# Re-timing of the attention kernel's per-batch side work: schedule tables, normalise slots and the sync queue's order

A Trainium2 kernel in raw Bass, reviewed for correctness before it was run.

## The reference

~~~python
import numpy as np
import jax
import jax.numpy as jnp
def _softmax(x, axis=-1):
    return jax.nn.softmax(x, axis=axis)
def _gelu(x):
    return jax.nn.gelu(x, approximate=True)
def _silu(x):
    return jax.nn.silu(x)
def _sigmoid(x):
    return jax.nn.sigmoid(x)
def _layernorm(x, axis=-1, eps=1e-05):
    m = jnp.mean(x, axis=axis, keepdims=True)
    v = jnp.var(x, axis=axis, keepdims=True)
    return (x - m) / jnp.sqrt(v + eps)
def _scatter_add(tgt, idx, src, axis=0):
    return tgt.at[idx].add(src)
def _segment_sum(src, seg, n):
    return jax.ops.segment_sum(src, seg, n)
kernel_name = 'mk_xattn_ffn_d1_seqx_r4_842b16'
def setup_inputs(seed: int=0):
    np.random.seed(seed)
    _w = jnp.asarray
    def _rec_inputs():
        import jax
        import jax.numpy as jnp
        _rk = jax.random.key(seed)
        x = -0.0002928 + 1 * jax.random.normal(jax.random.fold_in(_rk, 1), (8, 512, 256), jnp.float32)
        _lenS = 512 - jax.random.randint(jax.random.fold_in(_rk, 7), (8,), 0, max(1, 512 // 4) + 1, jnp.int32)
        _lenS2 = 512 - jax.random.randint(jax.random.fold_in(_rk, 8), (8,), 0, max(1, 512 // 4) + 1, jnp.int32)
        _ctx_1024P = jax.random.normal(jax.random.fold_in(_rk, 11), (8, 16, 256), jnp.float32)
        _ctx_1024c = jax.random.dirichlet(jax.random.fold_in(_rk, 511), 0.3 * jnp.ones((16,), jnp.float32), (8, 512))
        _ctx_1024t = jnp.einsum('bsk,bkd->bsd', _ctx_1024c, _ctx_1024P)
        _ctx_1024t = _ctx_1024t * jax.lax.rsqrt(jnp.mean(jnp.square(_ctx_1024t)) + 1e-12) * 0.953939
        ctx_1024 = -1.39393e-06 + 0.999914 * (_ctx_1024t + 0.3 * jax.random.normal(jax.random.fold_in(_rk, 611), (8, 512, 256), jnp.float32))
        return (x, ctx_1024)
    x, ctx_1024 = _rec_inputs()
    def _L0_xattn_setup():
        import jax, jax.numpy as jnp
        import numpy as np
        D_MODEL = 256
        NUM_HEADS = 16
        D_HEAD = D_MODEL // NUM_HEADS
        def _split_heads(x):
            B, L, _ = x.shape
            return x.reshape(B, L, NUM_HEADS, D_HEAD).transpose(0, 2, 1, 3)
        key = jax.random.key(seed)
        ks = jax.random.split(key, 10)
        B, L = (2, 512)
        s = 1.0 / np.sqrt(D_MODEL)
        inp = {'x_q': jax.random.normal(ks[0], (B, L, D_MODEL), jnp.float32), 'x_kv': jax.random.normal(ks[1], (B, L, D_MODEL), jnp.float32), 'wq': jax.random.normal(ks[2], (D_MODEL, D_MODEL), jnp.float32) * s, 'bq': jnp.zeros((D_MODEL,), jnp.float32), 'wk': jax.random.normal(ks[3], (D_MODEL, D_MODEL), jnp.float32) * s, 'bk': jnp.zeros((D_MODEL,), jnp.float32), 'wv': jax.random.normal(ks[4], (D_MODEL, D_MODEL), jnp.float32) * s, 'bv': jnp.zeros((D_MODEL,), jnp.float32), 'wo': jax.random.normal(ks[5], (D_MODEL, D_MODEL), jnp.float32) * s, 'bo': jnp.zeros((D_MODEL,), jnp.float32)}
        return inp
    _L0_xattn_all = _L0_xattn_setup()
    _L0_xattn_in = {k: v for k, v in _L0_xattn_all.items() if k in ('wq', 'bq', 'wk', 'bk', 'wv', 'bv', 'wo', 'bo')}
    del _L0_xattn_all
    def _L0_ffn_setup():
        import jax, jax.numpy as jnp
        import numpy as np
        B, S, D, H, E, K = (4, 512, 256, 512, 8, 2)
        TEMP = 5.0
        EPS = 1e-09
        key = jax.random.key(seed)
        k_x, k_wg, k_w1, k_w2 = jax.random.split(key, 4)
        scale = 0.02
        return {'x': jax.random.normal(k_x, (B, S, D), dtype=jnp.float32), 'Wg': jax.random.normal(k_wg, (D, E), dtype=jnp.float32) * scale, 'bg': jnp.zeros((E,), dtype=jnp.float32), 'W1': jax.random.normal(k_w1, (E, D, H), dtype=jnp.float32) * scale, 'b1': jnp.zeros((E, H), dtype=jnp.float32), 'W2': jax.random.normal(k_w2, (E, H, D), dtype=jnp.float32) * scale, 'b2': jnp.zeros((E, D), dtype=jnp.float32)}
    _L0_ffn_all = _L0_ffn_setup()
    _L0_ffn_in = {k: v for k, v in _L0_ffn_all.items() if k in ('Wg', 'bg', 'W1', 'b1', 'W2', 'b2')}
    del _L0_ffn_all
    return {'x': x, 'ctx_1024': ctx_1024, 'L0_xattn_wq': _L0_xattn_in['wq'], 'L0_xattn_bq': _L0_xattn_in['bq'], 'L0_xattn_wk': _L0_xattn_in['wk'], 'L0_xattn_bk': _L0_xattn_in['bk'], 'L0_xattn_wv': _L0_xattn_in['wv'], 'L0_xattn_bv': _L0_xattn_in['bv'], 'L0_xattn_wo': _L0_xattn_in['wo'], 'L0_xattn_bo': _L0_xattn_in['bo'], 'L0_ffn_Wg': _L0_ffn_in['Wg'], 'L0_ffn_bg': _L0_ffn_in['bg'], 'L0_ffn_W1': _L0_ffn_in['W1'], 'L0_ffn_b1': _L0_ffn_in['b1'], 'L0_ffn_W2': _L0_ffn_in['W2'], 'L0_ffn_b2': _L0_ffn_in['b2']}
def reference(x, ctx_1024, L0_xattn_wq, L0_xattn_bq, L0_xattn_wk, L0_xattn_bk, L0_xattn_wv, L0_xattn_bv, L0_xattn_wo, L0_xattn_bo, L0_ffn_Wg, L0_ffn_bg, L0_ffn_W1, L0_ffn_b1, L0_ffn_W2, L0_ffn_b2):
    import jax
    import jax.numpy as jnp
    def _L0_xattn_ref(x_q, x_kv, wq, bq, wk, bk, wv, bv, wo, bo):
        import jax, jax.numpy as jnp
        import numpy as np
        D_MODEL = 256
        NUM_HEADS = 16
        D_HEAD = D_MODEL // NUM_HEADS
        def _split_heads(x):
            B, L, _ = x.shape
            return x.reshape(B, L, NUM_HEADS, D_HEAD).transpose(0, 2, 1, 3)
        q = _split_heads(x_q @ wq.T + bq)
        k = _split_heads(x_kv @ wk.T + bk)
        v = _split_heads(x_kv @ wv.T + bv)
        scale = 1.0 / jnp.sqrt(jnp.asarray(D_HEAD, q.dtype))
        scores = jnp.einsum('bhqd,bhkd->bhqk', q, k) * scale
        attn = jax.nn.softmax(scores, axis=-1)
        out = jnp.einsum('bhqk,bhkd->bhqd', attn, v)
        B, H, Lq, Dh = out.shape
        out = out.transpose(0, 2, 1, 3).reshape(B, Lq, H * Dh)
        return out @ wo.T + bo
    def _L0_ffn_ref(x, Wg, bg, W1, b1, W2, b2):
        import jax, jax.numpy as jnp
        import numpy as np
        B, S, D, H, E, K = (4, 512, 256, 512, 8, 2)
        TEMP = 5.0
        EPS = 1e-09
        logits = jnp.einsum('bsd,de->bse', x, Wg) + bg
        probs = jax.nn.softmax(logits / TEMP, axis=-1)
        vals, idx = jax.lax.top_k(probs, K)
        onehot = jax.nn.one_hot(idx, E, dtype=x.dtype)
        mask = jnp.einsum('bske,bsk->bse', onehot, vals)
        gates = mask / (jnp.sum(mask, axis=-1, keepdims=True) + EPS)
        h = jax.nn.gelu(jnp.einsum('bsd,edh->besh', x, W1) + b1[None, :, None, :], approximate=False)
        out = jnp.einsum('besh,ehd->besd', h, W2) + b2[None, :, None, :]
        y = jnp.einsum('bse,besd->bsd', gates, out)
        return y
    x = x + _L0_xattn_ref(_layernorm(x, axis=-1), ctx_1024, L0_xattn_wq, L0_xattn_bq, L0_xattn_wk, L0_xattn_bk, L0_xattn_wv, L0_xattn_bv, L0_xattn_wo, L0_xattn_bo)
    x = x + _L0_ffn_ref(_layernorm(x, axis=-1), L0_ffn_Wg, L0_ffn_bg, L0_ffn_W1, L0_ffn_b1, L0_ffn_W2, L0_ffn_b2)
    return x
_drawn_inputs = setup_inputs
def setup_inputs(seed=0):
    import zlib
    import numpy as np
    out = dict(_drawn_inputs(seed))
    spreads = {'L0_xattn_bq': (0.0, 0.353),
     'L0_xattn_bk': (0.0, 0.8),
     'L0_xattn_bv': (0.0, 0.1),
     'L0_xattn_bo': (0.0, 0.1),
     'L0_ffn_bg': (0.0, 0.1),
     'L0_ffn_b1': (0.0, 0.515),
     'L0_ffn_b2': (0.0, 0.1)}
    factors = {}
    for name, (base, spread) in spreads.items():
        noise = np.random.default_rng([zlib.crc32(name.encode()), seed]).standard_normal(out[name].shape)
        drawn = base * np.exp(spread * noise) if base else spread * noise
        out[name] = jnp.asarray(drawn.astype(out[name].dtype))
    for name, factor in factors.items():
        out[name] = (out[name] * factor).astype(out[name].dtype)
    return out
~~~

## The kernel before

This version passed the check below.

Parts that the change does not touch are left out, as marked.

~~~python
from contextlib import ExitStack
import concourse.bass as bass
import concourse.mybir as mybir
from concourse.alu_op_type import AluOpType as ALU
ACT = mybir.ActivationFunctionType
AX = mybir.AxisListType
F32 = mybir.dt.float32
F32R = mybir.dt.float32r
BF16 = mybir.dt.bfloat16
I32 = mybir.dt.int32
P = 128
B, S, D = 8, 512, 256
H, DH = 16, 16
NT = S // P
DC = D // P
HPG = 4
NG = H // HPG
G = NG * B
HPF = P // DH
EPS = 1e-5
SCALE = DH ** -0.5
HALF = 64
PARTS = 3
ROW_M = 3 * DH
NP = NT * HPG // 2
RINGS = 3
PREP = {(0, 1): "K0a", (0, 2): "K0b", (0, 3): "Q0a", (1, 1): "Q0b", (2, 1): "Q1", (2, 3): "K1a", (2, 5): "K1b",
        (2, 7): "V0", (3, 1): "V1"}
NEXT = {(2, 4): "XT0", (2, 6): "XT1", (3, 4): "CT0", (3, 6): "CT1"}
FIRST = {(0, 1): "CT0", (0, 2): "CT1", (0, 3): "K0a", (0, 4): "XT0", (0, 5): "K0b", (0, 6): "XT1", (0, 7): "Q0a", (1, 1): "Q0b",
         (2, 1): "Q1", (2, 3): "K1a", (2, 5): "K1b", (2, 7): "V0", (3, 1): "V1"}
POST = {(0, 4): "OP0", (0, 5): "OP1", (0, 6): "OP2", (0, 7): "OP3",
        (3, 3): "XG0", (3, 5): "XG1", (3, 7): "LG"}
LATE = {(1, 3): "PX"}
LAST_POST = {(0, 4): "OP0", (0, 5): "OP1", (0, 6): "OP2", (0, 7): "OP3",
             (2, 5): "XG0", (2, 7): "XG1", (3, 1): "LG", (3, 6): "PX"}
LAST_LATE = {(1, 1): "PX"}
LN = {(0, 3): "stats0", (0, 5): "stats1", (0, 6): "sums"}
LN2 = {(1, 2): "stats0", (1, 5): "stats1", (1, 6): "sums"}
LAST_LN2 = {(1, 2): "stats0", (1, 4): "stats1", (1, 5): "sums"}
ROUTE = {(0, 1): "softmax", (0, 2): "first", (0, 4): "second", (0, 7): "gates"}
LAST_ROUTE = {(0, 1): "softmax", (0, 2): "first", (0, 3): "second", (0, 4): "gates"}
LAST_ROUTE_POST = {(3, 2): "softmax", (3, 3): "first", (3, 4): "second", (3, 5): "gates"}
SPLIT = {("K", 0): 0, ("Q", 0): 1, ("Q", 1): 2, ("K", 1): 3}
E, TOPK, HID = 8, 2, 512
HC = HID // P
TEMP, GATE_EPS = 5.0, 1e-9
TOKENS = B * S
CAP = TOKENS + P
ROWS = E * CAP + P
GATE0, TOKEN, ROW_W = D, D + E, D + E + 1
NO_TOKEN = 1 << 20
TILES = -(-(TOKENS * TOPK // P + E - 1) // 8) * 8
RING = 4
AHEAD = 8
def settle(eng, passed):
    eng.sem_inc(passed, 1)
class Chain:
    def __init__(self, eng, sem, length, n):
        self.eng, self.sem, self.length, self.base, self.k = eng, sem, length, length * n, 0
    def link(self, instruction):
        self.k += 1
        instruction.then_inc(self.sem, 1)
        self.eng.wait_ge(self.sem, self.base + self.k)
    def end(self):
        assert self.k == self.length, (self.k, self.length)
def units(i, g, p):
    u, out = NG * i + g, []
    if p == 0 and u + 1 < G:
        out.append(("MT", u + 1))
    last = i == B - 1
    for table, b in (((LAST_LATE if last else LATE), i - 2), ((LAST_POST if last else POST), i - 1),
                     ((FIRST if i == 0 else PREP), i + 1), (NEXT, i + 2)):
        if 0 <= b < B and (g, p) in table:
            out.append((table[g, p], b))
    return out
def st_op(u, p):
    return 2 * NP + 2 * (NP * u + p)
def mx_op(v, p):
    return NP * v + p if v < 2 else st_op(v - 2, p) + 1
def occupant(n):
    n -= RINGS
    while n >= 0:
        if n < 2 * NP:
            return "MX", n // NP, n % NP
        u, r = divmod(n - 2 * NP, 2 * NP)
        if r % 2 == 0:
            return "ST", u, r // 2
        if u + 2 < G:
            return "MX", u + 2, r // 2
        n -= RINGS
    return None
def build(nc, x, ctx_kv, wqT, bq, wkT, bk, wvT, bv, woT, bo, wg, bg, w1, b1, w2, b2, out):
    with ExitStack() as stack:
        def sb(name, shape, dt=F32):
            return stack.enter_context(nc.sbuf_tensor(name, shape, dt))
        def sem(name):
            return stack.enter_context(nc.semaphore(name))
        with ExitStack() as unsplit:
            x_all = unsplit.enter_context(nc.sbuf_tensor("x_all", [P, B * NT, D], F32))
            w1_sb = unsplit.enter_context(nc.sbuf_tensor("w1_sb", [P, E, DC, HID], F32))
        w2_lo = sb("w2_lo", [P, E, HC, D], F32R)
        w1_lo = sb("w1_lo", [P, E, DC, HID], F32R)
        wg_sb = sb("wg_sb", [P, DC, E])
        bg_sb = sb("bg_sb", [P, E])
        before = sb("before", [P, P], BF16)
        ones_bf = sb("ones_bf", [P, P], BF16)
        region = sb("region", [P, E])
        rank = sb("rank", [P, E])
        tile_no = sb("tile_no", [P, TILES])
        token = sb("token", [P, NT])
        pad = sb("pad", [P, ROW_W])
        xg = sb("xg", [P, NT, ROW_W])
        lg = sb("lg", [P, NT, E])
        ld = sb("ld", [P, NT, E])
        ex = sb("ex", [P, NT, E])
        pr = sb("pr", [P, NT, E])
        eq = sb("eq", [P, NT, E])
        sc = sb("sc", [P, NT, E])
        oh = [sb(f"oh{k}", [P, NT, E]) for k in range(TOPK)]
# ... lines 121 to 153 left out
        with ExitStack() as attention:
            def att(name, shape, dt=F32):
                return attention.enter_context(nc.sbuf_tensor(name, shape, dt))
# ... lines 157 to 204 left out
        ring = [stack.enter_context(nc.psum_tensor(f"ring{n}", [P, 2, S], F32)) for n in range(RINGS)]
        ps_pv = stack.enter_context(nc.psum_tensor("ps_pv", [P, S], F32))
        ps_x = stack.enter_context(nc.psum_tensor("ps_x", [P, S], F32))
# ... lines 208 to 211 left out
        q_dram = nc.dram_tensor("q_dram", (B, 2, PARTS * DH, 2, 2, 2, S), F32).ap()
        k_dram = nc.dram_tensor("k_dram", (B, 2, PARTS * DH, 2, 2, 2, S), F32).ap()
        xs_dram = nc.dram_tensor("xs_dram", (ROWS, ROW_W), F32).ap()
        x_tiles = x.rearrange("(n p) d -> p n d", p=P)
        kv_tiles = ctx_kv.rearrange("(n p) d -> p n d", p=P)
        out_tiles = out.rearrange("(n p) d -> p n d", p=P)
        names = ["XT0", "XT1", "CT0", "CT1", "K0a", "K0b", "Q0a", "Q0b", "Q1", "K1a", "K1b", "V0", "V1", "MT",
                 "OP0", "OP1", "OP2", "OP3", "XG0", "XG1", "LG", "PX", "CN"]
        full = {n: sem(f"full_{n}") for n in names}
        done = {n: sem(f"done_{n}") for n in names}
# ... lines 222 to 230 left out
        q_stored, k_stored = sem("q_stored"), sem("k_stored")
        stack_in = [sem(f"stack_in{g}") for g in range(NG)]
        m_in = [sem(f"m_in{g}") for g in range(NG)]
        v_in = sem("v_in")
        stats_done, rstd_done, xn_done = sem("stats_done"), sem("rstd_done"), sem("xn_done")
# ... lines 236 to 253 left out
        w2_last, w_hi_done, w_split, w1_hi_done = sem("w2_last"), sem("w_hi_done"), sem("w_split"), sem("w1_hi_done")
        need_done, need_chain = sem("need_done"), sem("need_chain")
        f_xt, f_xt_hi, f_xt_out = sem("f_xt"), sem("f_xt_hi"), sem("f_xt_out")
        f_h, f_h_out, f_gelu = sem("f_h"), sem("f_h_out"), sem("f_gelu")
        f_ht, f_ht_hi, f_ht_out = sem("f_ht"), sem("f_ht_hi"), sem("f_ht_out")
        f_y, f_y_out, f_scaled = sem("f_y"), sem("f_y_out"), sem("f_scaled")
        f_added = [sem(f"f_added{k}") for k in range(RING)]
        block = stack.enter_context(nc.Block())
        @block.sync
        def _(sp):
            def load_x(b):
                sp.dma_start(x_all[:, b * NT:(b + 1) * NT, :], x_tiles[:, b * NT:(b + 1) * NT, :]).then_inc(x_in[b], 16)
            def load_w1(e):
                sp.dma_start(w1_sb[:, bass.ds(e, 1)], w1[bass.ds(e, 1)].rearrange("e (c p) h -> p e c h", p=P)).then_inc(w1_in, 16)
            def load_kv(b):
                if b > 0:
                    sp.wait_ge(full["CT1"], b)
                sp.dma_start(kv[:], kv_tiles[:, b * NT:(b + 1) * NT, :]).then_inc(kv_in, 16)
            def load_stack(b, g):
                if b > 0:
                    sp.wait_ge(st_full, NP * (NG * (b - 1) + g + 1))
                    sp.wait_ge(max_full, NP * (NG * (b - 1) + g + 1))
                for dst, src, stored in ((k_st, k_dram, k_stored), (q_st, q_dram, q_stored)):
                    sp.wait_ge(stored, 16 * PARTS * (2 * b + g // 2 + 1))
                    settle(sp, passed_sp)
                    for h in range(2):
                        sp.dma_start(dst[HALF * h:HALF * h + ROW_M, 2 * g:2 * g + 2, :].bitcast(F32),
                                     src[bass.ds(b, 1), g // 2, :, g % 2, :, h, :].rearrange("o d r s -> (o d) r s")
                                     ).then_inc(stack_in[g], 16)
                        if dst is q_st and b > 0:
                            sp.dma_start(q_st[HALF * h + ROW_M:HALF * h + ROW_M + 1, 2 * g:2 * g + 2, :].bitcast(F32).rearrange("o r (c d) -> o (r c) d", d=D),
                                         pad[0:1, 0:D].unsqueeze(1).to_broadcast([1, 2 * S // D, D])).then_inc(stack_in[g], 16)
            def store_parts(kind, b, f):
                n, dram, order, stored = ((1, k_dram, (qk_hi, qk_lo, qk_hi), k_stored) if kind == "K" else
                                          (0, q_dram, (qk_hi, qk_hi, qk_lo), q_stored))
                sp.wait_ge(split_done, 8 * b + 2 * (SPLIT[kind, f] + 1))
                settle(sp, passed_sp)
                for part, src in enumerate(order):
                    sp.dma_start(dram[bass.ds(b, 1), f, part * DH:(part + 1) * DH].rearrange("o d g r h s -> (o d g r h) s"),
                                 src[:, n, :].bitcast(F32)).then_inc(stored, 16)
            def put_max(b, g):
                v = NG * b + g
                sp.wait_ge(done["MT"], v + 1)
                for j in range(HPG):
                    row = HALF * (j % 2) + ROW_M
                    sp.dma_start(q_st[row:row + 1, 2 * g + j // 2, :].bitcast(F32).rearrange("o (t q) -> o t q", q=P),
                                 mT[NT * j:NT * (j + 1), v % 2, :].bitcast(F32)).then_inc(m_in[g], 16)
            def put_o(u):
                b, g = divmod(u, NG)
                sp.wait_ge(o_out, u + 1)
                if b > 0 and g % 2 == 0:
                    sp.wait_ge(full["OP3"], b)
                for dst, part in ((numT, 0), (denT, DH)):
                    for j in range(HPG):
                        lo = HALF * (g % 2) + DH * j
                        sp.dma_start(dst[lo:lo + DH, g // 2, :], oT[2 * DH * j + part:2 * DH * j + part + DH, u % 2, :]).then_inc(o_in[u % 2], 16)
            def store_out(b):
                for t in range(NT):
                    sp.wait_ge(done[f"OP{t}"], b + 1)
                sp.dma_start(out_tiles[:, b * NT:(b + 1) * NT, :],
                             x_all[:, b * NT:(b + 1) * NT, :]).then_inc(out_done, 16)
            def load_w2(e, last=False):
                sp.wait_ge(out_done, 16 * (e + 1))
                sp.wait_ge(xg_done, NT * (e + 1))
                sp.dma_start(x_all[:, e * NT:(e + 1) * NT, :],
                             w2[bass.ds(e, 1)].rearrange("o (c p) d -> p (o c) d", p=P)).then_inc(w2_last if last else w2_in, 16)
            def body(i):
                if i + 2 < B:
                    load_kv(i + 2)
                if i + 3 < B:
                    load_x(i + 3)
                if i > 0:
                    load_stack(i, 3)
                put_max(i, 1)
                if i > 0:
                    put_o(NG * i - 1)
                if i + 1 < B:
                    store_parts("K", i + 1, 0)
                    store_parts("Q", i + 1, 0)
                put_max(i, 2)
                put_o(NG * i)
                if i + 1 < B:
                    load_stack(i + 1, 0)
                load_w1(i)
                if i + 1 < B:
                    load_stack(i + 1, 1)
                put_max(i, 3)
                put_o(NG * i + 1)
                if i > 0:
                    store_out(i - 1)
                if i + 1 < B:
                    store_parts("Q", i + 1, 1)
                    store_parts("K", i + 1, 1)
                    load_stack(i + 1, 2)
                    put_max(i + 1, 0)
                put_o(NG * i + 2)
                if i > 0:
                    load_w2(i - 1)
            load_kv(0)
            load_x(0)
            for w, src, bias, bsrc in ((wk_sb, wkT, bk_sb, bk), (wq_sb, wqT, bq_sb, bq)):
                sp.dma_start(w[:], src.rearrange("(c p) n -> p c n", p=P)).then_inc(qk_weights_in, 16)
                sp.dma_start(bias[:], bsrc.rearrange("(c p) -> p c", p=P), allow_slow_non_contiguous=True).then_inc(qk_weights_in, 16)
            for dst, src in ((wv_sb, wvT), (wo_sb, woT)):
                sp.dma_start(dst[:], src.rearrange("(c p) n -> p c n", p=P)).then_inc(weights_in, 16)
            sp.dma_start(wg_sb[:], wg.rearrange("(c p) e -> p c e", p=P)).then_inc(weights_in, 16)
            for dst, src in ((bg_sb, bg), (bv_sb, bv), (bo_sb, bo)):
                sp.dma_start(dst[:], src.partition_broadcast(P)).then_inc(weights_in, 16)
            sp.wait_ge(ones_set, 4)
            for h in range(2):
                row = HALF * h + ROW_M
                sp.dma_start(k_st[row:row + 1, :, :].bitcast(F32), oT[0:1, 0, :].unsqueeze(1).to_broadcast([1, H // 2, S])).then_inc(ones_in, 16)
            load_x(1)
            store_parts("K", 0, 0)
            store_parts("Q", 0, 0)
            load_stack(0, 0)
            load_stack(0, 1)
            load_kv(1)
            store_parts("Q", 0, 1)
            store_parts("K", 0, 1)
            load_stack(0, 2)
            load_stack(0, 3)
            put_max(0, 0)
            load_x(2)
            sp.wait_ge(pool_const, 11)
            sp.dma_start(xs_dram[E * CAP:, :], pad[:]).then_inc(dummy_in, 16)
            for i in range(B):
                body(i)
            put_o(G - 1)
            store_out(B - 1)
            load_w2(B - 1, last=True)
            sp.wait_ge(st_full, NP * G)
            sp.wait_ge(pv_done, NT * G)
            sp.dma_start(b1_sb[:], b1.rearrange("e h -> (e h)").partition_broadcast(P).rearrange("p (e h) -> p e h", e=E)).then_inc(b12_in, 16)
            sp.dma_start(b2_sb[:], b2.rearrange("e h -> (e h)").partition_broadcast(P).rearrange("p (e h) -> p e h", e=E)).then_inc(b12_in, 16)
            sp.wait_ge(pad_rows_done, 1)
            for e in range(E):
                row = sp.value_load(pad_rows[0:1, e:e + 1], min_val=0, max_val=ROWS - P)
                sp.dma_start(xs_dram[bass.ds(row, P), :], pad[:]).then_inc(padded, 16)
            sp.wait_ge(tab_done, 1)
            sp.wait_ge(dummy_in, 16)
            sp.wait_ge(scattered, 16 * TOPK * NT * B)
            sp.wait_ge(padded, 16 * E)
            def load_rows(j0, q=0, first=False):
                for k in range(AHEAD):
                    j = j0 + k
                    if not first:
                        sp.wait_ge(f_added[k % RING], 16 * (AHEAD // RING * (q - 1) + k // RING + 1))
                    row = sp.value_load(row_tab[0:1, bass.ds(j, 1)], min_val=0, max_val=ROWS - P)
                    sp.dma_start(xs[:, k, :], xs_dram[bass.ds(row, P), :]).then_inc(xs_in[k], 16)
            load_rows(0, first=True)
            with sp.Fori(1, TILES // AHEAD) as q:
                load_rows(q * AHEAD, q)
        @block.gpsimd
        def _(pool):
            nc.gpsimd.memset(oT[0:1, 0, :], 1.0).then_inc(ones_set, 1)
            nc.gpsimd.memset(pad[:], 0.0).then_inc(ones_set, 1)
            for st in (q_st, k_st):
                nc.gpsimd.memset(st[:].bitcast(F32), 0.0).then_inc(ones_set, 1)
            nc.gpsimd.memset(mhalf[:], -0.5).then_inc(pool_chain, 1)
            nc.gpsimd.memset(ident[:], 0.0).then_inc(pool_chain, 1)
            pool.wait_ge(pool_chain, 2)
            nc.gpsimd.affine_select(out=ident[:], in_=ident[:], compare_op=ALU.not_equal, fill=1.0, base=0,
                                    pattern=[[-1, P]], channel_multiplier=1).then_inc(ident_set, 1)
            nc.gpsimd.memset(v_aug[:], 0.0).then_inc(pool_chain, 1)
            pool.wait_ge(pool_chain, 3)
            nc.gpsimd.memset(v_aug[:, :, :, DH:2 * DH], 1.0).then_inc(pool_chain, 1)
            pool.wait_ge(pool_chain, 4)
            nc.gpsimd.memset(before[:], 1.0).then_inc(pool_const, 1)
            pool.wait_ge(pool_const, 1)
            nc.gpsimd.affine_select(out=before[:], in_=before[:], compare_op=ALU.is_gt, fill=0.0, base=0,
                                    pattern=[[1, P]], channel_multiplier=-1).then_inc(pool_const, 1)
            nc.gpsimd.memset(ones_bf[:], 1.0).then_inc(pool_const, 1)
            nc.gpsimd.memset(seen[:], 0.0).then_inc(pool_const, 1)
# ... lines 428 to 486 left out
            def place_v(b, g):
# ... lines 488 to 492 left out
                if b > 0:
                    pool.wait_ge(pv_done, NT * (NG * (b - 1) + g) + NT)
                settle(pool, passed_pool)
                heads = slice(HPG * DH * g, HPG * DH * (g + 1))
# ... lines 497 to 525 left out
            ln(1)
            for g in range(NG):
                place_v(0, g)
            add_bo(0)
# ... lines 530 to 558 left out
        def _(act):
# ... lines 560 to 562 left out
            def misc(name, b):
                kind = name[:2]
                act.wait_ge(full[name], b + 1)
                if kind == "XT" or kind == "CT":
                    if b > 0:
                        act.wait_ge(full["Q1" if kind == "XT" else "V1"], b)
                    dst = (xnT if kind == "XT" else kvT)[:, int(name[2]), :]
                    nc.scalar.copy(dst, ps_x[:]).then_inc(done[name], 1)
                elif name[0] == "V":
                    if b > 0:
                        act.wait_ge(v_in, NG * b)
                    nc.scalar.copy(v_flat[:, 2 * int(name[1]):2 * int(name[1]) + 2, :],
                                   ps_x[:].rearrange("p (t d) -> p t d", d=D)).then_inc(done[name], 1)
# ... lines 576 to 587 left out
                elif kind == "MT":
                    if b >= 2:
                        act.wait_ge(m_in[(b - 2) % NG], 64 * ((b - 2) // NG + 1))
                    nc.scalar.copy(mT[:, b % 2, :], ps_x[0:HPG * NT, 0:P]).then_inc(done["MT"], 1)
                elif kind == "XG":
# ... lines 593 to 605 left out
            def body(i):
                for g in range(NG):
                    u = NG * i + g
                    for p in range(NP):
                        kt, jp = divmod(p, 2)
# ... lines 611 to 619 left out
                        for name, b in units(i, g, p):
                            if name not in ("PX", "LG") and name[:2] != "OP":
                                misc(name, b)
                        if (g, p) == (3, 1) and i == B - 1:
                            route_exp(i - 1)
            for name in ("CT0", "CT1", "K0a", "K0b", "XT0", "XT1", "Q0a", "Q0b", "Q1", "K1a", "K1b", "V0", "V1"):
                misc(name, 0)
            misc("MT", 0)
# ... lines 628 to 675 left out
        def _(dve):
# ... lines 677 to 683 left out
            def ln(part, b):
                if part[:5] == "stats":
# ... lines 686 to 690 left out
                    last.then_inc(ln_chain, 1)
                elif part == "sums":
                    dve.wait_ge(ln_chain, 3 * b + 2)
                    if b > 0:
# ... lines 695 to 706 left out
            def normalise(b, c):
                u = NG * b + 2 * c + 1
                for w in (u - 1, u):
                    dve.wait_ge(o_in[w % 2], 16 * 2 * HPG * (w // 2 + 1))
# ... lines 711 to 713 left out
            def misc(name, b):
                if name == "LG":
                    route_logits(b)
                elif name == "PX":
                    route_rows(b)
                elif name[:2] == "OP":
# ... lines 720 to 724 left out
            def ln2(part, b):
                if part[:5] == "stats":
                    n = int(part[5])
                    dve.wait_ge(done["OP1" if n == 0 else "OP3"], b + 1)
                    dve.wait_ge(done["OP0" if n == 0 else "OP2"], b + 1)
                    settle(dve, passed_dve)
                    for t in (2 * n, 2 * n + 1):
# ... lines 732 to 775 left out
                if part == "softmax":
                    dve.wait_ge(exp_out, b + 1)
                    c = Chain(dve, soft_chain, 5, b)
                    c.link(v.tensor_reduce(esum[:], ex[:], AX.X, ALU.add))
                    c.link(v.reciprocal(erec[:], esum[:]))
                    c.link(v.tensor_tensor(pr[:], ex[:], over(erec[:]), ALU.mult))
                    largest(c, pr)
                    c.end()
                elif part == "first":
                    c = Chain(dve, first_chain, 4, b)
                    lowest(c, 0)
                    c.link(v.scalar_tensor_tensor(rest[:], oh[0][:], -2.0, pr[:], ALU.mult, ALU.add))
                    c.end()
                elif part == "second":
                    c = Chain(dve, second_chain, 5, b)
                    largest(c, rest)
                    lowest(c, 1)
                    c.end()
                    v.tensor_tensor(chosen[:], oh[0][:], oh[1][:], ALU.add).then_inc(chosen_done, 1)
                else:
                    route_gates(b)
            def route_gates(b):
                v = nc.vector
                c = Chain(dve, gg_chain, 2, b)
                c.link(v.scalar_tensor_tensor(gsum[:], top[0][:], GATE_EPS, top[1][:], ALU.add, ALU.add))
                c.link(v.reciprocal(grec[:], gsum[:]))
                dve.wait_ge(chosen_done, b + 1)
                v.tensor_tensor(gated[:], pr[:], chosen[:], ALU.mult).then_inc(gated_done, 1)
                dve.wait_ge(gated_done, b + 1)
                v.tensor_tensor(xg[:, :, GATE0:GATE0 + E], gated[:], over(grec[:]), ALU.mult).then_inc(gates_done, 1)
                c.end()
            def route_rows(b):
                v = nc.vector
                dve.wait_ge(full["PX"], b + 1)
                dve.wait_ge(gates_done, b + 1)
                v.tensor_tensor(row_of[:], ps_x[:, 0:NT * E].rearrange("p (t e) -> p t e", e=E), over_tiles(region[:]),
                                ALU.add).then_inc(done["PX"], 1)
                dve.wait_ge(done["PX"], b + 1)
                c = Chain(dve, gc_chain, 6, b)
                for k in range(TOPK):
                    c.link(v.tensor_tensor(row_k[:], row_of[:], oh[k][:], ALU.mult))
                    with nc.allow_low_precision(reason="integers below 2**24"):
                        c.link(v.tensor_reduce(rows[:, k, :], row_k[:], AX.X, ALU.add))
                c.link(v.tensor_reduce(batch_n[:], chosen[:].rearrange("p t e -> p e t"), AX.X, ALU.add))
                c.link(v.tensor_tensor(seen[:], seen[:], batch_n[:], ALU.add))
                c.end()
                dve.sem_inc(rows_done, 1)
            def split_first(kind, f):
                n, k = 1 if kind == "K" else 0, 2 * SPLIT[kind, f]
                for part in (("",) if (kind, f) == ("Q", 1) else ("a", "b")):
                    dve.wait_ge(done[f"{kind}{f}{part}"], 1)
                if f:
                    dve.wait_ge((q_stored, k_stored)[n], 16 * PARTS)
                nc.vector.tensor_copy(qk_hi[:, n, :], qk32[:, n, :]).then_inc(split_done, 1)
                dve.wait_ge(split_done, k + 1)
                nc.vector.tensor_tensor(qk_lo[:, n, :], qk32[:, n, :], qk_hi[:, n, :].bitcast(F32),
                                        ALU.subtract).then_inc(split_done, 1)
            def high_w1(e):
                dve.wait_ge(w1_in, 16 * E)
                dve.wait_ge(v_in, NG * B)
                dve.wait_ge(q_stored, 16 * PARTS * 2 * B)
                dve.wait_ge(k_stored, 16 * PARTS * 2 * B)
                nc.vector.tensor_copy(w1_hi[:, e], w1_sb[:, e]).then_inc(w1_hi_done, 1)
            def low_w1(e):
                dve.wait_ge(w1_hi_done, e + 1)
                nc.vector.tensor_tensor(w1_lo[:, e], w1_sb[:, e], w1_hi[:, e].bitcast(F32),
                                        ALU.subtract).then_inc(w_split, 1)
            def body(i):
                last = i == B - 1
                for g in range(NG):
                    u = NG * i + g
                    for p in range(NP):
                        if last and g >= 2:
                            e, low = divmod(NP * (g - 2) + p, 2)
                            if low:
                                low_w1(e)
                            else:
                                high_w1(e)
                        if u + 2 < G:
                            reduce_max(u + 2, p)
                        if i > 0 and (g, p) == (0, 3):
                            normalise(i - 1, 1)
                        if (g, p) == (2, 4):
                            normalise(i, 0)
                        for name, b in units(i, g, p):
                            if name in ("PX", "LG") or name[:2] == "OP":
                                misc(name, b)
                        if i + 2 < B and (g, p) in LN:
                            ln(LN[g, p], i + 2)
                        if i > 0 and (g, p) in (LAST_LN2 if last else LN2):
                            ln2((LAST_LN2 if last else LN2)[g, p], i - 1)
                        if i > 1 and (g, p) in (LAST_ROUTE if last else ROUTE):
                            route((LAST_ROUTE if last else ROUTE)[g, p], i - 2)
                        if last and (g, p) in LAST_ROUTE_POST:
                            route(LAST_ROUTE_POST[g, p], i - 1)
            for part in ("stats0", "stats1", "sums"):
                ln(part, 0)
            apply_first()
            for part in ("stats0", "stats1", "sums"):
                ln(part, 1)
            for kind, f in SPLIT:
                split_first(kind, f)
            for v in range(2):
                for p in range(NP):
                    reduce_max(v, p)
            for i in range(B):
                body(i)
            normalise(B - 1, 1)
            for name, b in (("OP0", B - 1), ("OP1", B - 1), ("OP2", B - 1), ("OP3", B - 1)):
                misc(name, b)
            for part in ("stats0", "stats1", "sums"):
                ln2(part, B - 1)
            apply_last(B - 1)
            def low_w2(e):
                dve.wait_ge(w_hi_done, e + 1)
                x = x_all[:, e * NT:(e + 1) * NT, :]
                nc.vector.tensor_tensor(w2_lo[:, e], x, w2_hi[:, e].bitcast(F32), ALU.subtract).then_inc(w_split, 1)
            for e in range(E // 2):
                low_w2(e)
            route_logits(B - 1)
            for part in ROUTE.values():
                route(part, B - 1)
            route_rows(B - 1)
            v = nc.vector
            dve.wait_ge(full["CN"], 1)
            c = Chain(dve, tab_chain, 15, 0)
            c.link(v.tensor_copy(counts[:], ps_x[:, 0:E]))
            c.link(v.tensor_tensor(ends[:], counts[:], region[:], ALU.add))
            v.tensor_copy(pad_rows[:], ends[:]).then_inc(pad_rows_done, 1)
            c.link(v.tensor_scalar(n_up[:], counts[:], float(P - 1), None, ALU.add))
            c.link(v.tensor_scalar(n_sh[:], n_up[:], P.bit_length() - 1, None, ALU.arith_shift_right))
            c.link(v.tensor_copy(n_tiles[:], n_sh[:]))
            dve.wait_ge(pad_rows_done, 1)
            c.link(v.tensor_tensor_scan(ends[:], ones_e[:], n_tiles[:], 0.0, ALU.mult, ALU.add))
            tiles = tile_no[:].unsqueeze(2).to_broadcast([P, TILES, E])
            c.link(v.tensor_tensor(past[:], tiles, ends[:].unsqueeze(1).to_broadcast([P, TILES, E]), ALU.is_ge))
            c.link(v.tensor_tensor(past_n[:], past[:], n_tiles[:].unsqueeze(1).to_broadcast([P, TILES, E]), ALU.mult))
            c.link(v.tensor_reduce(e_of[:], past[:], AX.X, ALU.add))
            c.link(v.tensor_reduce(first_of[:], past_n[:], AX.X, ALU.add))
            c.link(v.tensor_scalar(e_tab[:], e_of[:], float(E - 1), None, ALU.min))
            c.link(v.tensor_scalar(live[:], e_of[:], float(E), float(P), ALU.is_lt, ALU.mult))
            for r in range(RING):
                v.tensor_scalar(need_up[:, :, r], first_of[:], float(RING - 1 - r), None, ALU.add).then_inc(need_chain, 1)
            dve.wait_ge(need_chain, RING)
            c.link(v.tensor_tensor(first_of[:], tile_no[:], first_of[:], ALU.subtract))
            c.link(v.tensor_tensor(first_of[:], first_of[:], live[:], ALU.mult))
            c.link(v.scalar_tensor_tensor(row_tab[:], e_of[:], float(CAP), first_of[:], ALU.mult, ALU.add))
            assert c.k == 15, c.k
            dve.sem_inc(tab_done, 1)
            v.tensor_scalar(need_sh[:], need_up[:], RING.bit_length() - 1, None, ALU.arith_shift_right).then_inc(need_chain, 1)
            dve.wait_ge(need_chain, RING + 1)
            v.tensor_scalar(need[:], need_sh[:], 1.0, 16.0, ALU.max, ALU.mult).then_inc(need_done, 1)
            for e in range(E // 2, E):
                low_w2(e)
            dve.wait_ge(b12_in, 32)
            def expert_of(j):
                return dve.value_load(e_tab[0:1, bass.ds(j, 1)], min_val=0, max_val=E - 1)
            def low_xt(j, k):
                dve.wait_ge(f_xt_hi, j + 1)
                v.tensor_tensor(xsT_lo[:, k % 2], ps_xt[k % 2][:, 0:DC * P].rearrange("p (c t) -> p c t", t=P),
                                xsT_hi[:, k % 2].bitcast(F32), ALU.subtract).then_inc(f_xt_out, 1)
            def low_ht(j, k):
                dve.wait_ge(f_ht_hi, j + 1)
# ... lines 939 to 982 left out
        def _(pe):
# ... lines 984 to 994 left out
            def score(v, p):
                b, g = divmod(v, NG)
                kt, jp = divmod(p, 2)
                if p == 0:
# ... lines 999 to 1005 left out
            def score_t(u, p):
                b, g = divmod(u, NG)
                kt, jp = divmod(p, 2)
                if p == 0:
# ... lines 1010 to 1016 left out
            def pv(u, kt):
                b, g = divmod(u, NG)
                pe.wait_ge(exp_done, NP * u + 2 * (kt + 1))
                if kt == 0:
                    if u > 0:
                        pe.wait_ge(o_out, u)
                    pe.wait_ge(v_in, NG * b + g + 1)
                for j in range(HPG):
                    mm = nc.tensor.matmul(ps_pv[2 * DH * j:2 * DH * (j + 1), :], v_aug[:, kt, HPG * g + j, :],
                                          probs[:, kt, j, :], start=(kt == 0), stop=(kt == NT - 1))
                mm.then_inc(pv_done, 1)
            def misc(name, b):
# ... lines 1029 to 1071 left out
                elif name == "LG":
# ... lines 1073 to 1079 left out
                    mm.then_inc(full[name], 1)
                elif name == "PX":
                    claim(name, b + 1)
                    pe.wait_ge(chosen_done, b + 1)
# ... lines 1084 to 1092 left out
            def body(i):
                for g in range(NG):
                    u = NG * i + g
                    for p in range(NP):
                        score_t(u, p)
# ... lines 1098 to 1105 left out
            pe.wait_ge(ident_set, 1)
            for name in ("CT0", "CT1", "K0a", "K0b", "XT0", "XT1", "Q0a", "Q0b", "Q1", "K1a", "K1b", "V0", "V1"):
                if name == "K0a":
                    pe.wait_ge(qk_weights_in, 16 * 4)
                if name == "V0":
# ... lines 1111 to 1120 left out
            pv(G - 1, NT - 1)
            for name in ("OP0", "OP1", "OP2", "OP3", "XG0", "XG1", "LG", "PX", "CN"):
                misc(name, B - 1)
            pe.wait_ge(tab_done, 1)
# ... lines 1125 to 1187 left out
INPUTS = ["x", "ctx_1024", "L0_xattn_wq", "L0_xattn_bq", "L0_xattn_wk", "L0_xattn_bk", "L0_xattn_wv", "L0_xattn_bv",
          "L0_xattn_wo", "L0_xattn_bo", "L0_ffn_Wg", "L0_ffn_bg", "L0_ffn_W1", "L0_ffn_b1", "L0_ffn_W2", "L0_ffn_b2"]
def kernel(**inputs):
# ... lines 1191 to 1195 left out
    for name in INPUTS:
# ... lines 1197 to 1204 left out
        args.append(nc.dram_tensor(f"in_{name}", a.shape, mybir.dt.from_np(a.dtype), kind="ExternalInput").ap())
    out = nc.dram_tensor("out_0", (TOKENS, D), F32, kind="ExternalOutput").ap()
# ... lines 1207 to 1210 left out
~~~

## The change

The change spreads the side work of each batch more evenly over the 32 steps of the attention loop. The next batch's first K and Q projections finish inside group 0, and the previous batch's output projection moves to group 1 with its second layer norm after it. The row placement of the batch before that moves forward into group 0. The two `normalise` slots and the `put_o` transfers move later to match, so that neither the vector engine nor the sync queue waits on attention outputs that are not yet ready.

~~~diff
--- before.py
+++ after.py
@@ -23,22 +23,22 @@
 PARTS = 3
 ROW_M = 3 * DH
 NP = NT * HPG // 2
 RINGS = 3
-PREP = {(0, 1): "K0a", (0, 2): "K0b", (0, 3): "Q0a", (1, 1): "Q0b", (2, 1): "Q1", (2, 3): "K1a", (2, 5): "K1b",
+PREP = {(0, 1): "K0a", (0, 3): "K0b", (0, 5): "Q0a", (0, 7): "Q0b", (2, 1): "Q1", (2, 3): "K1a", (2, 5): "K1b",
         (2, 7): "V0", (3, 1): "V1"}
 NEXT = {(2, 4): "XT0", (2, 6): "XT1", (3, 4): "CT0", (3, 6): "CT1"}
 FIRST = {(0, 1): "CT0", (0, 2): "CT1", (0, 3): "K0a", (0, 4): "XT0", (0, 5): "K0b", (0, 6): "XT1", (0, 7): "Q0a", (1, 1): "Q0b",
          (2, 1): "Q1", (2, 3): "K1a", (2, 5): "K1b", (2, 7): "V0", (3, 1): "V1"}
-POST = {(0, 4): "OP0", (0, 5): "OP1", (0, 6): "OP2", (0, 7): "OP3",
+POST = {(1, 1): "OP0", (1, 3): "OP1", (1, 4): "OP2", (1, 5): "OP3",
         (3, 3): "XG0", (3, 5): "XG1", (3, 7): "LG"}
-LATE = {(1, 3): "PX"}
-LAST_POST = {(0, 4): "OP0", (0, 5): "OP1", (0, 6): "OP2", (0, 7): "OP3",
+LATE = {(0, 6): "PX"}
+LAST_POST = {(1, 1): "OP0", (1, 3): "OP1", (1, 4): "OP2", (1, 5): "OP3",
              (2, 5): "XG0", (2, 7): "XG1", (3, 1): "LG", (3, 6): "PX"}
-LAST_LATE = {(1, 1): "PX"}
+LAST_LATE = {(0, 7): "PX"}
 LN = {(0, 3): "stats0", (0, 5): "stats1", (0, 6): "sums"}
-LN2 = {(1, 2): "stats0", (1, 5): "stats1", (1, 6): "sums"}
-LAST_LN2 = {(1, 2): "stats0", (1, 4): "stats1", (1, 5): "sums"}
+LN2 = {(1, 5): "stats0", (2, 0): "stats1", (2, 1): "sums"}
+LAST_LN2 = {(1, 4): "stats0", (1, 6): "stats1", (1, 7): "sums"}
 ROUTE = {(0, 1): "softmax", (0, 2): "first", (0, 4): "second", (0, 7): "gates"}
 LAST_ROUTE = {(0, 1): "softmax", (0, 2): "first", (0, 3): "second", (0, 4): "gates"}
 LAST_ROUTE_POST = {(3, 2): "softmax", (3, 3): "first", (3, 4): "second", (3, 5): "gates"}
 SPLIT = {("K", 0): 0, ("Q", 0): 1, ("Q", 1): 2, ("K", 1): 3}
@@ -330,21 +330,22 @@
                 if i + 1 < B:
                     store_parts("K", i + 1, 0)
                     store_parts("Q", i + 1, 0)
                 put_max(i, 2)
-                put_o(NG * i)
                 if i + 1 < B:
                     load_stack(i + 1, 0)
                 load_w1(i)
                 if i + 1 < B:
                     load_stack(i + 1, 1)
                 put_max(i, 3)
-                put_o(NG * i + 1)
+                put_o(NG * i)
                 if i > 0:
                     store_out(i - 1)
                 if i + 1 < B:
                     store_parts("Q", i + 1, 1)
                     store_parts("K", i + 1, 1)
+                put_o(NG * i + 1)
+                if i + 1 < B:
                     load_stack(i + 1, 2)
                     put_max(i + 1, 0)
                 put_o(NG * i + 2)
                 if i > 0:
@@ -852,11 +853,11 @@
                             else:
                                 high_w1(e)
                         if u + 2 < G:
                             reduce_max(u + 2, p)
-                        if i > 0 and (g, p) == (0, 3):
+                        if i > 0 and (g, p) == (0, 7):
                             normalise(i - 1, 1)
-                        if (g, p) == (2, 4):
+                        if (g, p) == (3, 4):
                             normalise(i, 0)
                         for name, b in units(i, g, p):
                             if name in ("PX", "LG") or name[:2] == "OP":
                                 misc(name, b)
~~~

## The check

The check is the build for the chip, then a run in the instruction-level simulator with its race detector on. The run must end, and the outputs must be finite and agree with the reference within bounds. The ways it can end:

A. it passes
B. a data race: two accesses to the same memory (SBUF, PSUM or DRAM) that nothing orders, a PSUM bank conflict among them
C. a semaphore race: a wait that different increments can meet, or an increment or clear that is not ordered with a wait and can change what the wait sees
D. deadlock or hang: instructions wait on each other for ever, whether the build finds the cycle, the simulator stops, or the run times out
E. NaN or inf turns up in an output or on the way
F. wrong values: finite, but they differ from the reference by more than the check allows
G. a read of memory that was never written or still holds another tile's data, or an access out of bounds
H. the build refuses the kernel: no space, an operand or instruction that the hardware rules do not allow, or a check of the builder such as low-precision accumulation
I. the chip stops the program with an error

## The review, before the run

The tensor, scalar and vector engines walk `units(i, g, p)` in the same order. The hazards are therefore waits whose producer now stands later in the same in-order stream, and shared buffers whose protection relied on the old position.

**Row placement against gates (least trusted place).** `LATE` now holds `(0, 6): "PX"` for batch i-2. `ROUTE` is unchanged: softmax (0,1), first (0,2), second (0,4), gates (0,7), also for batch i-2.
- On the vector engine, PX runs `route_rows(b)`, which waits on `full["PX"]` and then on `dve.wait_ge(gates_done, b + 1)`.
- The increment of `gates_done` shown in the code is the final `xg` multiply in `route_gates(b)`, on the same vector queue, once per batch.
- The first trip with both is i = 2, b = 0. At (0,4) "second" raises `chosen_done` to 1, so PE can run PX and raise `full["PX"]`.
- At (0,6) the vector engine waits for `gates_done >= 1` while the count is 0. The increment is emitted at (0,7), behind the wait.
- The old slot (1,3) came after (0,7). The last trip is also sound: `LAST_ROUTE` puts gates at (0,4) and `LAST_LATE` puts PX at (0,7). Trips 2 to 6 use the inverted pair.

Once the vector queue stops, `done["PX"]` never rises, so `ps_x` is never released. `reduce_max` stops too, and PE, ACT and SP run out of work. Nothing outside the vector queue is shown to supply the missing count.

**Before trip 2.** The other moves need checking in case one fails earlier.
- `put_o(4i)` now follows `put_max(i, 3)`, which needs MT of unit 4i+3, made at p = 0 of unit 4i+2. The `oT` slot is next needed by the output of unit 4i+2. The trailing `pv(G - 1, NT - 1)` indicates that this output is finished during the following unit. No cycle.
- `put_o(4i+1)` follows the K1 store, fed by K1b at (2,5). Its slot is next needed by unit 4i+3. No cycle.
- `normalise(i, 0)` at (3,4) needs `o_in` for units 4i and 4i+1. Both transfers are issued before `load_stack(i + 1, 2)`, which itself needs unit 4i+2's scores and the Q1 and K1 stores ahead of it in the queue. Safe.
- `normalise(i - 1, 1)` at (0,7) needs `put_o(4i - 1)`, issued after `put_max(i, 1)`, which needs MT from p = 0 of unit 4i. Safe, and before OP0 at (1,1).
- `numT`/`denT` reuse: `put_o` with even g waits for `full["OP3"] >= b`. OP3 is now at (1,5), while `put_o(4i)` is reached only after unit 4i+2 has begun. `put_o(4i+1)` follows that wait in the same queue. Ordered.
- `store_out(i - 1)` waits on all four OP counts, which rise at (1,1) to (1,5). Safe.
- `ln2`: stats0 at (1,5) follows OP1 at (1,3). Stats1 at (2,0) follows OP3 at (1,5). Sums at (2,1) precede XG0 at (3,3). The last-trip table has the same order.
- `PREP` keeps the order K0a, K0b, Q0a, Q0b, Q1, K1a, K1b. `split_done` thresholds and store order therefore still match.

**PSUM.** `ps_x` occupants are claimed in table order, and no name is dropped or doubled. The score rings and `ps_pv` are not touched. The body of `claim` is not shown, so a small doubt stays there.

**Shapes, dtypes, space, numerics.** No operand, allocation or arithmetic changes. The build has nothing new to refuse, and no new uninitialised read appears.

Chances: A 2, B 2, C 1, D 93, E 0, F 1, G 1, H 0, I 0.

Forecast: D.

## The result

The version deadlocked.

~~~text
DeadlockException: Deadlock detected!
simulate(): machine quiescent with 13 timeline(s) still parked — deadlock:
  core 0 I-1748: parked on SemWait { wait: SyncWait { sync_type: semaphore, id: 179, ant_name: Some("stats_done"), wait_mode: sem_ge_imm, wait_value: Some(5), wait_reg: None }, receive_overhead_ns: 35 }
  core 0 I-1750: parked on DeviceAcquire { device: Engine { engine: Pool, component: WAIT_STAGE }, role: OTHER, parts: DeviceParts { mask: 65535, mode: 0 } }
  core 0 I-3413: parked on SemWait { wait: SyncWait { sync_type: semaphore, id: 107, ant_name: Some("full_Q0b"), wait_mode: sem_ge_imm, wait_value: Some(4), wait_reg: None }, receive_overhead_ns: 4 }
  core 0 I-410: parked on SemWait { wait: SyncWait { sync_type: semaphore, id: 167, ant_name: Some("split_done"), wait_mode: sem_ge_imm, wait_value: Some(28), wait_reg: None }, receive_overhead_ns: 0 }
  core 0 I-4847: parked on SemWait { wait: SyncWait { sync_type: semaphore, id: 208, ant_name: Some("gates_done"), wait_mode: sem_ge_imm, wait_value: Some(1), wait_reg: None }, receive_overhead_ns: 7 }
  core 0 I-4849: parked on DeviceAcquire { device: Engine { engine: DVE, component: WAIT_STAGE }, role: OTHER, parts: DeviceParts { mask: 65535, mode: 0 } }
  core 0 I-4851: parked on DeviceAcquire { device: Engine { engine: DVE, component: WAIT_STAGE }, role: OTHER, parts: DeviceParts { mask: 65535, mode: 0 } }
  core 0 I-4853: parked on DeviceAcquire { device: Engine { engine: DVE, component: WAIT_STAGE }, role: OTHER, parts: DeviceParts { mask: 65535, mode: 0 } }
  core 0 I-4855: parked on DeviceAcquire { device: Engine { engine: DVE, component: WAIT_STAGE }, role: OTHER, parts: DeviceParts { mask: 65535, mode: 0 } }
  core 0 I-4857: parked on DeviceAcquire { device: Engine { engine: DVE, component: WAIT_STAGE }, role: OTHER, parts: DeviceParts { mask: 65535, mode: 0 } }
  core 0 I-4859: parked on DeviceAcquire { device: Engine { engine: DVE, component: WAIT_STAGE }, role: OTHER, parts: DeviceParts { mask: 65535, mode: 0 } }
  core 0 I-4861: parked on DeviceAcquire { device: Engine { engine: DVE, component: WAIT_STAGE }, role: OTHER, parts: DeviceParts { mask: 65535, mode: 0 } }
  core 0 I-8233: parked on SemWait { wait: SyncWait { sync_type: semaphore, id: 144, ant_name: Some("done_PX"), wait_mode: sem_ge_imm, wait_value: Some(1), wait_reg: None }, receive_overhead_ns: 12 }
  Core 0: DVE waits for an instruction of its own.
  The program has branches, so an instruction said to be still to come may never run.
[cut]
~~~

## The repair

A later version passed the same check. Against the failing version:

~~~diff
--- before.py
+++ after.py
@@ -25,19 +25,19 @@
 NP = NT * HPG // 2
 RINGS = 3
 PREP = {(0, 1): "K0a", (0, 3): "K0b", (0, 5): "Q0a", (0, 7): "Q0b", (2, 1): "Q1", (2, 3): "K1a", (2, 5): "K1b",
         (2, 7): "V0", (3, 1): "V1"}
 NEXT = {(2, 4): "XT0", (2, 6): "XT1", (3, 4): "CT0", (3, 6): "CT1"}
 FIRST = {(0, 1): "CT0", (0, 2): "CT1", (0, 3): "K0a", (0, 4): "XT0", (0, 5): "K0b", (0, 6): "XT1", (0, 7): "Q0a", (1, 1): "Q0b",
          (2, 1): "Q1", (2, 3): "K1a", (2, 5): "K1b", (2, 7): "V0", (3, 1): "V1"}
 POST = {(1, 1): "OP0", (1, 3): "OP1", (1, 4): "OP2", (1, 5): "OP3",
         (3, 3): "XG0", (3, 5): "XG1", (3, 7): "LG"}
-LATE = {(0, 6): "PX"}
+LATE = {(1, 6): "PX"}
 LAST_POST = {(1, 1): "OP0", (1, 3): "OP1", (1, 4): "OP2", (1, 5): "OP3",
              (2, 5): "XG0", (2, 7): "XG1", (3, 1): "LG", (3, 6): "PX"}
 LAST_LATE = {(0, 7): "PX"}
 LN = {(0, 3): "stats0", (0, 5): "stats1", (0, 6): "sums"}
 LN2 = {(1, 5): "stats0", (2, 0): "stats1", (2, 1): "sums"}
 LAST_LN2 = {(1, 4): "stats0", (1, 6): "stats1", (1, 7): "sums"}
 ROUTE = {(0, 1): "softmax", (0, 2): "first", (0, 4): "second", (0, 7): "gates"}
 LAST_ROUTE = {(0, 1): "softmax", (0, 2): "first", (0, 3): "second", (0, 4): "gates"}
 LAST_ROUTE_POST = {(3, 2): "softmax", (3, 3): "first", (3, 4): "second", (3, 5): "gates"}
~~~

## Why

**The fault.** The table entry `LATE = {(0, 6): "PX"}` puts the row placement of batch i-2 at step (0,6). `ROUTE` was left with `(0, 7): "gates"` for the same batch. Both run on the vector engine, and row placement waits on the semaphore that the gates step raises.

**Code order.** In the vector engine's `body(i)`, each step emits `reduce_max`, then `normalise`, then the `misc` work from `units(i, g, p)`, then `ln`, `ln2` and `route`.
- The waiter stands first. At (0,6), `misc("PX", b)` calls `route_rows(b)`, which emits `dve.wait_ge(gates_done, b + 1)`.
- The holder stands after it in the same queue. At (0,7), `route("gates", b)` reaches `route_gates(b)`, whose last multiply into `xg` carries `.then_inc(gates_done, 1)`.

So the vector engine waits for its own later instruction. The tool says the same: "DVE waits for an instruction of its own."

**The numbers.** `LATE` is applied to `i - 2`, and `ROUTE` only under `i > 1`. The first trip that has both is i = 2 with b = 0.
- At (0,4), "second" raises `chosen_done` to 1, so the PE wait `chosen_done >= 1` can pass and PX can run.
- At (0,6), the wait is `gates_done >= 1` while the count is 0. The tool shows I-4847 parked on `gates_done` with value 1. Seven further entries are parked on DVE's `WAIT_STAGE`.

**What follows from it.** The other parked waits carry values that fit trip 2.
- `done_PX >= 1` (I-8233) would be raised by the add in `route_rows`, which is behind the wait. It is presumably PE claiming `ps_x` for its next use. The body of `claim` is left out.
- `full_Q0b >= 4` is ACT's `misc("Q0b", 3)`. `PREP` puts it at (0,7) for batch i+1 = 3.
- `split_done >= 28` is 8·3 + 2·(1+1), which is `store_parts("Q", 3, 0)` on the sync queue.
- `stats_done >= 5`, presumably on Pool, fits the layer norm of batch 4. The vector engine's "sums" for that batch is also at (0,6), but after `misc`. The lines that raise `stats_done` are left out.

**The repair.** Only one line changes: `LATE = {(1, 6): "PX"}`. Step (1,6) comes after (0,7), so the increment of `gates_done` to b + 1 stands ahead of the wait in `route_rows(b)`. The old slot (1,3) is now used by OP1. Step (1,6) follows OP3 at (1,5). This restores the producer-before-consumer order, and the wait itself is untouched. It is a cure, not a silenced check.

Step (0,7) would not have been enough, because `body` calls `misc` before `route` within a step (not run).

`LAST_LATE` stays at (0,7). In the last trip `LAST_ROUTE` has gates at (0,4), so that order was already sound. The repair diff also leaves as they were the moved `PREP`, `POST` and `LN2` slots, and it does not touch the `put_o` order or the `normalise` slots. The repaired version passed with those moves in place, so they are not part of the fault.

**Not settled.** The result does not name the engine of every parked entry. Whether an earlier step than (1,6) would also pass is not run.

## On a chip

The fault should hang a chip too: the Trainium skill, in "PSUM — Partial Sum Buffer", says the VectorE queue is strict FIFO, so the increment of `gates_done` cannot overtake the wait ahead of it. Its page "Debugging Trainium Hangs" lists an unsatisfiable set of semaphore waits as a cause of kernel hangs. No chip run is shown.

## The review in hindsight

The forecast of D was right, and the named place was the one that failed. The deciding step was to set the new `LATE` slot against the unchanged `ROUTE` slot for the same batch: "At (0,6) the vector engine waits for `gates_done >= 1` while the count is 0. The increment is emitted at (0,7), behind the wait." The tool's parked wait has that semaphore and that value.

The review also checked `chosen_done`. That showed that PE could feed PX and that the block was the vector queue's own. It confined the fault correctly: "Trips 2 to 6 use the inverted pair", with the last trip's tables in order.

Its list of stopped engines, "PE, ACT and SP run out of work", left out Pool, which the tool shows with an instruction parked at its `WAIT_STAGE`. This did not affect the forecast. Its findings that the other moves are safe fit the repair, which changed one table entry and passed.

## What to carry to other kernels

When a schedule table moves a consumer earlier, list every semaphore it waits on and find the step that raises each one for the same batch, in every table, edited or not. If waiter and producer share one in-order engine queue, the producer must be emitted first, and within one step the call order in the loop body decides. Check ordinary and last-trip tables separately, and start at the first trip where both entries are active, since here trips 0 and 1 have neither.
